# A change to a kernel

A Trainium2 kernel in Tile for eight cores. Each change is traced through the code before it is run; then its result is given, and at the end why.

## The kernel

This version passes the check below. Lines that stand in the diff are not repeated here, as marked.

~~~python
from concourse import mybir
import concourse.bass as bass
# ... lines 3 to 8 stand in the diff
N = 1024
T = 8
F = 64
E = 64
NHEAD = 8
HID = 128
NPAIR = 6
EPS = 1e-5
BIG = 1e30
def input_shard_spec():
    return {"x": (("core_a", "core_b", "hbm"), None, None)}
def kernel(tc, ins, outs):
    nc = tc.nc
    out = outs[0]
    v, s, g, pe = nc.vector, nc.scalar, nc.gpsimd, nc.tensor
    import contextlib
    with contextlib.ExitStack() as es:
        cp = es.enter_context(tc.sbuf_pool(name="const", bufs=1))
# ... lines 27 to 291 stand in the diff
                pe.matmul(ps[:, c * 512:(c + 1) * 512], lhsT=fcW2[64 * k:64 * k + 64, :],
                          rhs=prT[64 * k:64 * k + 64, c * 512:(c + 1) * 512], start=True, stop=True)
# ... lines 294 to 303 stand in the diff
        v.tensor_scalar(out=cg[:], in0=cg[:], scalar1=0.5, scalar2=0.5, op0=ALU.mult, op1=ALU.add)
        def layernorm(src, dst, wp):
            sm = wp.tile([128, T], F32, name="lnsum")
            v.tensor_reduce(out=sm[:], in_=src[:], axis=AX.X, op=ALU.add)
            v.tensor_scalar(out=sm[:], in0=sm[:], scalar1=1.0 / 64, scalar2=None, op0=ALU.mult)
            cen = wp.tile([128, T, 64], F32, name="lncen")
            v.tensor_tensor(out=cen[:], in0=src[:], in1=sm[:].unsqueeze(2).to_broadcast([128, T, 64]), op=ALU.subtract)
            sq = wp.tile([128, T, 64], F32, name="lnsq")
            s.activation(out=sq[:], in_=cen[:], func=ACT.Square)
            vr = wp.tile([128, T], F32, name="lnvar")
            v.tensor_reduce(out=vr[:], in_=sq[:], axis=AX.X, op=ALU.add)
            v.tensor_scalar(out=vr[:], in0=vr[:], scalar1=1.0 / 64, scalar2=EPS, op0=ALU.mult, op1=ALU.add)
            rs = wp.tile([128, T], F32, name="lnrs")
            g.tensor_tensor(out=rs[:], in0=vr[:], in1=halfneg[:], op=ALU.pow)
            v.tensor_tensor(out=dst, in0=cen[:], in1=rs[:].unsqueeze(2).to_broadcast([128, T, 64]), op=ALU.mult)
        dif = lp.tile([128, T, 64], F32, name="dif")
        v.tensor_tensor(out=dif[:], in0=pr[:, :, 1, :], in1=pr[:, :, 0, :], op=ALU.subtract)
        v.tensor_tensor(out=dif[:], in0=dif[:], in1=cg[:].unsqueeze(2).to_broadcast([128, T, 64]), op=ALU.mult)
        v.tensor_tensor(out=dif[:], in0=dif[:], in1=pr[:, :, 0, :], op=ALU.add)
        v.tensor_tensor(out=dif[:], in0=dif[:], in1=xn[:], op=ALU.add)
        x1 = cp.tile([128, T, 64], F32, name="x1")
# ... lines 325 to 332 stand in the diff
        s.copy(out=WhT[:], in_=ps[:])
        ps = big()
        for h in range(NHEAD):
# ... lines 336 to 342 stand in the diff
        s.copy(out=WhaT[:], in_=ps[:, :, 0:65])
        ps = big()
        for h in range(NHEAD):
            pe.matmul(ps[0:65, h * 64:(h + 1) * 64], lhsT=WhaT[:, h, :], rhs=Wo[:, h, :], start=True, stop=True)
        WW2 = cp.tile([65, NHEAD, 64], BF, name="WW2")
        s.activation(out=WW2[:], in_=ps[0:65, 0:512].rearrange("p (h f) -> p h f", h=NHEAD), func=ACT.Copy, scale=0.01)
# ... lines 349 to 370 stand in the diff
        for q in range(2):
# ... lines 372 to 417 stand in the diff
            an = wp.tile([128, 2, 4, 64], BF, name="an")
            v.tensor_tensor(out=an[:], in0=avv[:, :, :, 0:64],
                            in1=rZ[:, h, :].rearrange("p (q t) -> p q t", q=2).unsqueeze(3).to_broadcast([128, 2, 4, 64]), op=ALU.mult)
            ps = psU.tile([128, N], BF, name="U")
            transposes(ps, lambda t: an[:, t // 4, t % 4, :], 64)
            ava = avas[h % 2]
            v.tensor_copy(out=ava[0:64, :], in_=ps[0:64, :])
            cat = wp.tile([128, N], BF, name="cat")
            for c in range(2):
                cs = slice(c * 512, (c + 1) * 512)
                up = psU.tile([128, 512], F32, name="U")
                pe.matmul(up[:], lhsT=Wha[:, h, :], rhs=ava[:, cs], start=True, stop=True)
                v.tensor_scalar(out=cat[:, cs], in0=up[:], scalar1=0.0, scalar2=0.99, op0=ALU.max, op1=ALU.mult)
            for t in range(T):
                pe.matmul(hout[:, t, :], lhsT=cat[:, t * 128:(t + 1) * 128], rhs=Wo[:, h, :],
                          start=(h == 0 and t == 0), stop=False, skip_group_check=True)
                pe.matmul(hout[:, t, :], lhsT=ava[:, t * 128:(t + 1) * 128], rhs=WW2[:, h, :],
                          start=False, stop=(h == NHEAD - 1), skip_group_check=True)
        h2a = cp.tile([128, T, 67], BF, name="h2a")
        v.tensor_copy(out=h2a[:, :, 0:64], in_=hout[:])
        h2v = cp.tile([128, T, 65], BF, name="h2v")
        g.memset(h2v[:, :, 64:65], 1.0)
        g.tensor_copy(out=h2v[:, :, 0:64], in_=h2a[:, :, 0:64])
        sq = wp.tile([128, T, 64], F32, name="lnsq")
        s.activation(out=sq[:], in_=h2a[:, :, 0:64], func=ACT.Square)
        D2 = cp.tile([128, T], F32, name="D2")
# ... lines 444 to 450 stand in the diff
        Y2 = cp.tile([128, N], BF, name="Y2")
# ... lines 452 to 458 stand in the diff
        v.tensor_tensor(out=res[:].rearrange("p (q t) f -> p q t f", q=2), in0=opv[:, :, :, 0:64],
                        in1=rZ[:, NHEAD, :].rearrange("p (q t) -> p q t", q=2).unsqueeze(3).to_broadcast([128, 2, 4, 64]), op=ALU.mult)
        v.tensor_tensor(out=res[:], in0=res[:], in1=bo[:].unsqueeze(1).to_broadcast([128, T, 64]), op=ALU.add)
        v.scalar_tensor_tensor(out=res[:], in0=res[:], scalar=0.01, in1=res[:], op0=ALU.mult, op1=ALU.max)
        v.tensor_tensor(out=res[:], in0=res[:], in1=x1[:], op=ALU.add)
        mine = cp.tile([128, T * 64], BF, name="mine")
        layernorm(res, mine[:].rearrange("p (t f) -> p t f", t=T), wp)
        every_t = wp.tile([128, 8, T * 64], BF, name="every", bufs=1)
        every = every_t[:]
        with tc.collective(replica_groups=[list(range(8))], shared_outs=[every], sems=1) as cc:
            (recv,) = cc.sems
            inc = cc.remote_dma_broadcast_einops(every, mine[:], remote_sem=recv, repeat="R p f -> S p R f")
            cc.wait_inc(recv, inc, acquire=[every])
        nc.sync.dma_start(out=out[:, :, :].rearrange("r (p t) f -> p r (t f)", t=T), in_=every)
~~~

## The check

Each version is built for the chip and then run in the instruction-level simulator with its race detector on. The run must end, and the outputs must be finite and agree with the reference within bounds. A version can fail by a data race, a semaphore race, a deadlock, NaN or inf, wrong values, a read of memory that it has not written, or a refusal by the build. The simulator fills memory that was never written with NaN and refuses most reads of bytes that still belong to an earlier tile. Tile gives a tile its slot at its first write; tiles of one tag take their slots in the order in which the code first writes them, while other ready work may be reordered; a deadlock over slots is found when the kernel is built.

## Change 1, to the kernel above

~~~diff
--- before.py
+++ after.py
@@ -3,6 +3,7 @@
 F32 = mybir.dt.float32
 BF = mybir.dt.bfloat16
 U16 = mybir.dt.uint16
+I16 = mybir.dt.int16
 ALU = mybir.AluOpType
 ACT = mybir.ActivationFunctionType
 AX = mybir.AxisListType
@@ -27,265 +28,304 @@
         l0 = contextlib.ExitStack()
         lp = l0.enter_context(tc.sbuf_pool(name="l0", bufs=1))
         wp = l0.enter_context(tc.sbuf_pool(name="l0work", bufs=2))
-        psS = es.enter_context(tc.psum_pool(name="psS", bufs=2))
-        psH = es.enter_context(tc.psum_pool(name="psH", bufs=1))
-        psU = es.enter_context(tc.psum_pool(name="psU", bufs=1))
-        psA = es.enter_context(tc.psum_pool(name="psA", bufs=1))
-        def big():
-            return psS.tile([128, N], F32, name="S")
-        def acc():
-            return psA.tile([128, N], F32, name="A")
-        xn = cp.tile([128, T, F], BF, name="xn")
-        nc.sync.dma_start(out=xn[:], in_=ins["x"][0, :, :].rearrange("(p t) f -> p t f", t=T))
-        Hd = lp.tile([128, T, 2, E], BF, name="Hd")
-        Hsrc = ins["L0_gnn_H"][:, :].rearrange("(p t) e -> p t e", t=T)
-        nc.scalar.dma_start(out=Hd[:, :, 0, :], in_=Hsrc)
-        nc.scalar.dma_start(out=Hd[:, :, 1, :], in_=Hsrc)
-        WW = cp.tile([64, 128], BF, name="WW")
-        nc.sync.dma_start(out=WW[:, 0:64], in_=ins["L0_gnn_W"][:, :])
-        nc.sync.dma_start(out=WW[:, 64:128], in_=ins["L0_gnn_W_ind"][:, :])
-        a3 = cp.tile([64, 3], BF, name="a3")
+        p0 = l0.enter_context(tc.psum_pool(name="p0", bufs=1))
+        def big(dt=F32):
+            return p0.tile([128, N], dt, name="S", bufs=2)
+        def bank(shape=(128, 512), dt=F32):
+            return p0.tile(list(shape), dt, name="b", bufs=4)
+        ld = nc.sync.dma_start
+        Hn = lp.tile([128, T, E], BF, name="Hn")
+        ld(out=Hn[:], in_=ins["L0_gnn_H"][:, :].rearrange("(p t) e -> p t e", t=T))
+        xn = lp.tile([128, T, F], BF, name="xn")
+        nc.scalar.dma_start(out=xn[:], in_=ins["x"][0, :, :].rearrange("(p t) f -> p t f", t=T))
+        WW = lp.tile([64, 128], BF, name="WW")
+        ld(out=WW[:, 0:64], in_=ins["L0_gnn_W"][:, :])
+        nc.scalar.dma_start(out=WW[:, 64:128], in_=ins["L0_gnn_W_ind"][:, :])
+        a3 = lp.tile([64, 3], BF, name="a3")
         for i, k in enumerate(("a_node", "a_gn", "a_ge")):
-            nc.gpsimd.dma_start(out=a3[:, i:i + 1], in_=ins["L0_gnn_" + k][:].rearrange("(p o) -> p o", o=1))
-        fcW2 = cp.tile([128, HID], BF, name="fcW2")
-        nc.gpsimd.dma_start(out=fcW2[0:64, :], in_=ins["L0_gnn_fcW"][:, :])
-        nc.gpsimd.dma_start(out=fcW2[64:128, :], in_=ins["L0_gnn_fcW"][:, :])
-        fcb16 = cp.tile([128, 2], BF, name="fcb16")
-        nc.gpsimd.dma_start(out=fcb16[:, 0:1], in_=ins["L0_gnn_fcb"][:].rearrange("(p o) -> p o", o=1))
-        nc.gpsimd.dma_start(out=fcb16[:, 1:2], in_=ins["L0_gnn_av"][:].rearrange("(p o) -> p o", o=1))
+            ld(out=a3[:, i:i + 1], in_=ins["L0_gnn_" + k][:].rearrange("(p o) -> p o", o=1))
+        fcW2 = lp.tile([128, HID], BF, name="fcW2")
+        ld(out=fcW2[0:64, :], in_=ins["L0_gnn_fcW"][:, :])
+        ld(out=fcW2[64:128, :], in_=ins["L0_gnn_fcW"][:, :])
+        fcb16 = lp.tile([128, 2], BF, name="fcb16")
+        ld(out=fcb16[:, 0:1], in_=ins["L0_gnn_fcb"][:].rearrange("(p o) -> p o", o=1))
+        ld(out=fcb16[:, 1:2], in_=ins["L0_gnn_av"][:].rearrange("(p o) -> p o", o=1))
         adjn = lp.tile([128, T, N], BF, name="adjn")
         asrc = ins["adj"][:, :].rearrange("(p t) m -> p t m", t=T)
         for q in range(4):
-            (nc.sync if q % 2 else nc.scalar).dma_start(out=adjn[:, 2 * q:2 * q + 2, :], in_=asrc[:, 2 * q:2 * q + 2, :])
+            ld(out=adjn[:, 2 * q:2 * q + 2, :], in_=asrc[:, 2 * q:2 * q + 2, :])
         Wha = cp.tile([65, NHEAD, HID], BF, name="Wha")
-        nc.sync.dma_start(out=Wha[0:64, :, :], in_=ins["L1_gnn_Wh"][:, :, :].rearrange("h f d -> f h d"))
-        nc.sync.dma_start(out=Wha[64:65, :, :], in_=ins["L1_gnn_bh"][:, :].rearrange("(o h) d -> o h d", o=1))
+        ld(out=Wha[0:64, :, :], in_=ins["L1_gnn_Wh"][:, :, :].rearrange("h f d -> f h d"))
+        ld(out=Wha[64:65, :, :], in_=ins["L1_gnn_bh"][:, :].rearrange("(o h) d -> o h d", o=1))
         Wo = cp.tile([128, NHEAD, 64], BF, name="Wo")
-        nc.sync.dma_start(out=Wo[:], in_=ins["L1_gnn_W_out"][:, :].rearrange("(h d) c -> d h c", d=128))
+        ld(out=Wo[:], in_=ins["L1_gnn_W_out"][:, :].rearrange("(h d) c -> d h c", d=128))
         bo = cp.tile([128, 64], BF, name="bo")
-        nc.sync.dma_start(out=bo[:], in_=ins["L1_gnn_b_out"][:].partition_broadcast(128))
+        ld(out=bo[:], in_=ins["L1_gnn_b_out"][:].partition_broadcast(128))
         ident = cp.tile([128, 128], BF, name="ident")
         g.memset(ident[:], 0.0)
         g.affine_select(out=ident[:], in_=ident[:], compare_op=ALU.not_equal, fill=1.0, base=0,
                         pattern=[[-1, 128]], channel_multiplier=1)
-        blkI = cp.tile([128, 64], BF, name="blkI")
-        v.tensor_tensor(out=blkI[:], in0=ident[:, 0:64], in1=ident[:, 64:128], op=ALU.add)
-        oneb = cp.tile([128, 128], BF, name="oneb")
-        v.memset(oneb[:], 0.0)
-        v.memset(oneb[0:64, 0:64], 1.0)
-        v.memset(oneb[64:128, 64:128], 1.0)
-        tri = lp.tile([128, 128], BF, name="tri")
-        g.memset(tri[:], 1.0)
-        g.affine_select(out=tri[:], in_=tri[:], compare_op=ALU.is_ge, fill=0.0, base=0,
+        iok = lp.tile([128, 512], I16, name="iok")
+        g.iota(iok[:], pattern=[[1, 512]], base=0, channel_multiplier=0)
+        stri = lp.tile([128, 128], BF, name="stri")
+        g.memset(stri[:], 1.0)
+        g.affine_select(out=stri[:], in_=stri[:], compare_op=ALU.is_gt, fill=0.0, base=0,
                         pattern=[[1, 128]], channel_multiplier=-1)
-        v.memset(tri[0:64, 64:128], 0.0)
-        slot = lp.tile([128, NPAIR], F32, name="slot")
-        for p in range(NPAIR):
-            g.memset(slot[0:64, p:p + 1], float(2 * p + 1))
-            g.memset(slot[64:128, p:p + 1], float(2 * p + 2))
+        p1 = lp.tile([128, 1], F32, name="p1")
+        g.iota(p1[:], pattern=[[0, 1]], base=1, channel_multiplier=1, allow_small_or_imprecise_dtypes=True)
+        zer = lp.tile([128, T * E], BF, name="zer")
+        v.memset(zer[:], 0.0)
         halfneg = cp.tile([128, T], F32, name="halfneg")
         g.memset(halfneg[:], -0.5)
-        neg1 = cp.tile([128, 1], F32, name="neg1")
+        neg1 = lp.tile([128, 1], F32, name="neg1")
         g.memset(neg1[:], -1.0)
-        selD = cp.tile([64, NHEAD, 64], BF, name="selD")
+        selD = cp.tile([128, 4, 128], BF, name="selD")
         g.memset(selD[:], 0.0)
-        for h in range(NHEAD):
-            g.memset(selD[:, h, h:h + 1], -1.0)
-            g.memset(selD[:, h, 32 + h:33 + h], -1.0)
-        sel = cp.tile([128, NHEAD], BF, name="sel")
+        for j in range(4):
+            g.memset(selD[0:64, j, 64 + j:65 + j], -1.0)
+            g.memset(selD[64:128, j, j:j + 1], -1.0)
+        sel = cp.tile([128, 4], BF, name="sel")
         g.memset(sel[:], 0.0)
-        for b0 in (64, 96):
-            g.affine_select(out=sel[b0:b0 + 32, :], in_=sel[b0:b0 + 32, :], compare_op=ALU.not_equal, fill=1.0,
-                            base=0, pattern=[[-1, NHEAD]], channel_multiplier=1)
+        for b0 in (0, 64):
+            g.affine_select(out=sel[b0:b0 + 64, :], in_=sel[b0:b0 + 64, :], compare_op=ALU.not_equal, fill=1.0,
+                            base=0, pattern=[[-1, 4]], channel_multiplier=1)
         YT = cp.tile([128, NHEAD, N], BF, name="YT")
-        g.tensor_copy(out=YT[64:128, :, :], in_=sel[64:128, :].unsqueeze(2).to_broadcast([64, NHEAD, N]))
-        X = cp.tile([128, N], BF, name="X")
-        fcbav = cp.tile([128, 2], F32, name="fcbav")
+        for j in range(4):
+            g.tensor_copy(out=YT[64:128, 2 * j, :], in_=sel[64:128, j:j + 1].to_broadcast([64, N]))
+            g.tensor_copy(out=YT[0:64, 2 * j + 1, :], in_=sel[0:64, j:j + 1].to_broadcast([64, N]))
+        fcbav = lp.tile([128, 2], F32, name="fcbav")
         v.tensor_copy(out=fcbav[:], in_=fcb16[:])
-        avr = cp.tile([128, 128], BF, name="avr")
+        avr = lp.tile([128, 128], BF, name="avr")
         v.tensor_copy(out=avr[:], in_=fcb16[:, 1:2].to_broadcast([128, 128]))
         def transposes(dst, src_of_t, rows):
             for t in range(T):
                 pe.transpose(dst[0:rows, t * 128:(t + 1) * 128], src_of_t(t), ident[:])
-        ps = psS.tile([128, N], BF, name="S")
+        md = lp.tile([128, T, 2, E], BF, name="md")
+        v.tensor_scalar(out=md[:], in0=Hn[:].unsqueeze(2).to_broadcast([128, T, 2, E]), scalar1=0.0, scalar2=None, op0=ALU.is_gt)
+        m1 = lp.tile([128, T * E], BF, name="m1")
+        v.tensor_scalar(out=m1[:], in0=Hn[:].rearrange("p t e -> p (t e)"), scalar1=0.0, scalar2=None, op0=ALU.is_gt)
+        cs = lp.tile([128, T, E], F32, name="cs")
+        v.tensor_tensor_scan(out=cs[:].rearrange("p t e -> p (t e)"), data0=m1[:], data1=zer[:], initial=0.0, op0=ALU.add, op1=ALU.add)
+        r0 = lp.tile([128, T + 1], F32, name="r0")
+        g.memset(r0[:], 0.0)
+        v.tensor_copy(out=r0[:, 1:T + 1], in_=cs[:, :, E - 1])
+        deg = lp.tile([128, T], BF, name="deg")
+        v.tensor_tensor(out=deg[:], in0=r0[:, 1:T + 1], in1=r0[:, 0:T], op=ALU.subtract)
+        ps = bank()
+        pe.matmul(ps[:, 0:T], lhsT=stri[:], rhs=deg[:], start=True, stop=True)
+        hd = lp.tile([128, T], F32, name="hd")
+        v.tensor_scalar(out=hd[:], in0=deg[:], scalar1=0.5, scalar2=-0.5, op0=ALU.mult, op1=ALU.add)
+        off = lp.tile([128, T], F32, name="off")
+        v.tensor_copy(out=off[:], in_=ps[:, 0:T])
+        cen = lp.tile([128, T], F32, name="cen")
+        v.scalar_tensor_tensor(out=cen[:], in0=off[:], scalar=-1.0, in1=hd[:], op0=ALU.mult, op1=ALU.subtract)
+        pad = lp.tile([128, T], F32, name="pad")
+        v.tensor_tensor(out=pad[:], in0=off[:], in1=r0[:, 0:T], op=ALU.subtract)
+        SEL = lp.tile([128, T, 512], BF, name="SEL")
+        for t in range(T):
+            ab = wp.tile([128, 512], BF, name="ab")
+            s.activation(out=ab[:], in_=iok[:], func=ACT.Abs, bias=cen[:, t:t + 1])
+            v.tensor_scalar(out=SEL[:, t, :], in0=ab[:], scalar1=hd[:, t:t + 1], scalar2=None, op0=ALU.is_le)
+        v.tensor_tensor(out=cs[:], in0=cs[:], in1=pad[:].unsqueeze(2).to_broadcast([128, T, E]), op=ALU.add)
+        v.tensor_tensor(out=cs[:].rearrange("p t e -> p (t e)"), in0=cs[:].rearrange("p t e -> p (t e)"), in1=m1[:], op=ALU.mult)
+        pm = lp.tile([128, 4, T, E], BF, name="pm")
+        for j in range(4):
+            v.tensor_scalar(out=pm[:, j, :, :], in0=cs[:], scalar1=-128.0 * j, scalar2=None, op0=ALU.add)
+        ps = big(BF)
+        transposes(ps, lambda t: md[:, t, :, :].rearrange("p a e -> p (a e)"), 128)
+        negT = lp.tile([128, N], BF, name="negT")
+        v.tensor_scalar(out=negT[:], in0=ps[:], scalar1=1.0, scalar2=BIG, op0=ALU.subtract, op1=ALU.mult)
+        negn = lp.tile([128, T, E], BF, name="negn")
+        v.tensor_scalar(out=negn[:].rearrange("p t e -> p (t e)"), in0=m1[:], scalar1=1.0, scalar2=BIG, op0=ALU.subtract, op1=ALU.mult)
+        ps = big(BF)
         transposes(ps, lambda t: xn[:, t, :], 64)
         xT = lp.tile([64, N], BF, name="xT")
-        v.tensor_copy(out=xT[:], in_=ps[0:64, :])
-        md = lp.tile([128, T, 2, E], BF, name="md")
-        v.tensor_scalar(out=md[:], in0=Hd[:], scalar1=0.0, scalar2=None, op0=ALU.is_gt)
-        ps = psS.tile([128, N], BF, name="S")
-        transposes(ps, lambda t: md[:, t, :, :].rearrange("p a e -> p (a e)"), 128)
-        mT = lp.tile([128, N], BF, name="mT")
-        v.tensor_copy(out=mT[:], in_=ps[:])
-        negT = lp.tile([128, N], BF, name="negT")
-        v.tensor_scalar(out=negT[:], in0=mT[:], scalar1=1.0, scalar2=BIG, op0=ALU.subtract, op1=ALU.mult)
-        negn = lp.tile([128, T, E], BF, name="negn")
-        g.tensor_scalar(out=negn[:], in0=md[:, :, 0, :], scalar1=-1.0, scalar2=BIG, op0=ALU.add, op1=ALU.mult)
-        ps = big()
-        for c in range(2):
-            pe.matmul(ps[:, c * 512:(c + 1) * 512], lhsT=tri[:], rhs=mT[:, c * 512:(c + 1) * 512], start=True, stop=True)
-        rk = lp.tile([128, N], BF, name="rk")
-        v.tensor_tensor(out=rk[:], in0=ps[:], in1=mT[:], op=ALU.mult)
-        OH = []
-        for p in range(NPAIR):
-            o = lp.tile([128, N], BF, name=f"OH{p}")
-            v.tensor_scalar(out=o[:], in0=rk[:], scalar1=slot[:, p:p + 1], scalar2=None, op0=ALU.is_equal)
-            OH.append(o)
-        ps = psS.tile([128, N], BF, name="S")
+        s.copy(out=xT[:], in_=ps[0:64, :])
+        ps = bank((128, 512), BF)
         pe.transpose(ps[0:64, 0:64], WW[:, 0:64], ident[0:64, 0:64])
         WT = lp.tile([64, 64], BF, name="WT")
         v.tensor_copy(out=WT[:], in_=ps[0:64, 0:64])
-        ps = big()
+        ps = bank()
         pe.matmul(ps[0:64, 0:2], lhsT=WT[:], rhs=a3[:, 0:2], start=True, stop=True)
-        wan = lp.tile([64, 2, 128], BF, name="wan")
-        v.tensor_copy(out=wan[:], in_=ps[0:64, 0:2].unsqueeze(2).to_broadcast([64, 2, 128]))
-        ps = big()
-        psv = ps[:].rearrange("p (t f) -> p t f", t=T)
-        for t in range(T):
-            pe.matmul(psv[:, t, :], lhsT=xT[:, t * 128:(t + 1) * 128], rhs=WW[:], start=True, stop=True)
-        hn = lp.tile([128, T, 64], BF, name="hn")
-        v.tensor_copy(out=hn[:], in_=psv[:, :, 0:64])
-        xin = lp.tile([128, T, 65], BF, name="xin")
-        g.memset(xin[:, :, 64:65], 1.0)
-        s.copy(out=xin[:, :, 0:64], in_=psv[:, :, 64:128])
+        wan = lp.tile([64, 128], BF, name="wan")
+        v.tensor_copy(out=wan[:], in_=ps[0:64, 0:1].to_broadcast([64, 128]))
+        W3 = lp.tile([64, 130], BF, name="W3")
+        g.tensor_copy(out=W3[:, 0:128], in_=WW[:])
+        v.tensor_copy(out=W3[:, 128:129], in_=ps[0:64, 1:2])
         ps = big()
         for c in range(2):
-            pe.matmul(ps[:, c * 512:(c + 1) * 512], lhsT=wan[:, 0, :], rhs=xT[:, c * 512:(c + 1) * 512], start=True, stop=True)
+            pe.matmul(ps[:, c * 512:(c + 1) * 512], lhsT=wan[:], rhs=xT[:, c * 512:(c + 1) * 512], start=True, stop=True)
         sl = lp.tile([128, N], F32, name="sl")
         s.activation(out=sl[:], in_=ps[:], func=ACT.Relu, scale=0.8)
         v.scalar_tensor_tensor(out=sl[:], in0=ps[:], scalar=0.2, in1=sl[:], op0=ALU.mult, op1=ALU.add)
-        lg = sl
         mx = lp.tile([128, 1], F32, name="mx")
-        v.tensor_tensor_reduce(out=lg[:], in0=sl[:], in1=negT[:], scale=1.0, scalar=-3e38, op0=ALU.add, op1=ALU.max, accum_out=mx[:])
+        v.tensor_tensor_reduce(out=sl[:], in0=sl[:], in1=negT[:], scale=1.0, scalar=-3e38, op0=ALU.add, op1=ALU.max, accum_out=mx[:])
         nmx = lp.tile([128, 1], F32, name="nmx")
         v.tensor_scalar(out=nmx[:], in0=mx[:], scalar1=-1.0, scalar2=None, op0=ALU.mult)
         al = lp.tile([128, N], BF, name="al")
         Ze = lp.tile([128, 1], F32, name="Ze")
-        s.activation(out=al[:], in_=lg[:], func=ACT.Exp, bias=nmx[:], accum_out=Ze[:])
+        s.activation(out=al[:], in_=sl[:], func=ACT.Exp, bias=nmx[:], accum_out=Ze[:])
         rZe = lp.tile([128, 1], F32, name="rZe")
         v.reciprocal(out=rZe[:], in_=Ze[:])
-        ps = psS.tile([128, N], BF, name="S")
+        hn = lp.tile([128, T, 66], BF, name="hn")
+        xin = lp.tile([128, T, 65], BF, name="xin")
+        g.memset(xin[:, :, 64:65], 1.0)
+        for q in range(4):
+            ps = bank()
+            psv = ps[:, 0:258].rearrange("p (t f) -> p t f", t=2)
+            for k in range(2):
+                t = 2 * q + k
+                pe.matmul(psv[:, k, :], lhsT=xT[:, t * 128:(t + 1) * 128], rhs=W3[:, 0:129], start=True, stop=True)
+            tq = slice(2 * q, 2 * q + 2)
+            v.tensor_copy(out=hn[:, tq, 0:64], in_=psv[:, :, 0:64])
+            v.tensor_copy(out=hn[:, tq, 64:65], in_=psv[:, :, 128:129])
+            v.tensor_tensor(out=hn[:, tq, 65:66], in0=psv[:, :, 128:129], in1=hn[:, tq, 64:65], op=ALU.subtract)
+            s.copy(out=xin[:, tq, 0:64], in_=psv[:, :, 64:128])
+        ps = big(BF)
         transposes(ps, lambda t: al[:, t * 128:(t + 1) * 128], 128)
         alT = lp.tile([128, N], BF, name="alT")
         v.tensor_copy(out=alT[:], in_=ps[:])
-        ps = big()
-        wdup = lp.tile([64, 128], BF, name="wdup")
-        g.tensor_copy(out=wdup[:, 0:64], in_=WW[:, 0:64])
-        g.tensor_copy(out=wdup[:, 64:128], in_=WW[:, 0:64])
-        for c in range(2):
-            pe.matmul(ps[:, c * 512:(c + 1) * 512], lhsT=wdup[:], rhs=xT[:, c * 512:(c + 1) * 512], start=True, stop=True)
-        hT = lp.tile([128, N], BF, name="hT")
-        s.copy(out=hT[:], in_=ps[:])
-        ps = big()
+        ps = bank()
         for t in range(T):
-            pe.matmul(ps[:, 0:64], lhsT=alT[:, t * 128:(t + 1) * 128], rhs=hn[:, t, :], start=(t == 0), stop=(t == T - 1))
-        agg = lp.tile([128, 128], BF, name="agg")
-        v.tensor_scalar(out=agg[:], in0=ps[:, 0:64].unsqueeze(1).to_broadcast([128, 2, 64]), scalar1=rZe[:], scalar2=None, op0=ALU.mult)
-        aggm = lp.tile([128, 128], BF, name="aggm")
-        v.scalar_tensor_tensor(out=aggm[:], in0=agg[:], scalar=-1.0, in1=oneb[:], op0=ALU.mult, op1=ALU.mult)
-        aggp = lp.tile([128, 128], BF, name="aggp")
-        v.scalar_tensor_tensor(out=aggp[:], in0=agg[:], scalar=1.0, in1=oneb[:], op0=ALU.add, op1=ALU.mult)
-        aggd = lp.tile([128, 128], BF, name="aggd")
-        v.tensor_tensor(out=aggd[:], in0=agg[:], in1=oneb[:], op=ALU.mult)
-        ps = psS.tile([128, N], BF, name="S")
-        pe.transpose(ps[:, 0:128], agg[:], ident[:])
+            pe.matmul(ps[:, 0:64], lhsT=alT[:, t * 128:(t + 1) * 128], rhs=hn[:, t, 0:64], start=(t == 0), stop=(t == T - 1))
+        agg = lp.tile([128, 64], BF, name="agg")
+        v.tensor_scalar(out=agg[:], in0=ps[:, 0:64], scalar1=rZe[:], scalar2=None, op0=ALU.mult)
+        aggm = lp.tile([128, 66], BF, name="aggm")
+        g.tensor_scalar(out=aggm[:, 0:64], in0=agg[:], scalar1=-1.0, scalar2=0.0, op0=ALU.mult, op1=ALU.add)
+        ps = bank((128, 512), BF)
+        pe.transpose(ps[0:64, 0:128], agg[:], ident[:])
         agT = lp.tile([64, 128], BF, name="agT")
         v.tensor_copy(out=agT[:], in_=ps[0:64, 0:128])
-        ps = big()
+        ps = bank()
         pe.matmul(ps[:, 0:1], lhsT=agT[:], rhs=a3[:, 2:3], start=True, stop=True)
-        aeh = lp.tile([128, 1], F32, name="aeh")
-        v.tensor_scalar(out=aeh[:], in0=ps[:, 0:1], scalar1=0.5, scalar2=None, op0=ALU.mult)
+        v.tensor_copy(out=aggm[:, 64:65], in_=ps[:, 0:1])
+        v.tensor_tensor(out=aggm[:, 65:66], in0=ps[:, 0:1], in1=aggm[:, 64:65], op=ALU.subtract)
         ea = lp.tile([64, 64], F32, name="ea")
         s.activation(out=ea[:], in_=agT[:, 0:64], func=ACT.Exp)
         v.tensor_scalar(out=ea[:], in0=ea[:], scalar1=1.0, scalar2=-1.0, op0=ALU.min, op1=ALU.add)
         heT = lp.tile([64, 64], BF, name="heT")
         v.tensor_tensor(out=heT[:], in0=ea[:], in1=agT[:, 0:64], op=ALU.max)
-        ps = big()
+        ps = bank()
         pe.matmul(ps[:, 0:64], lhsT=fcW2[0:64, :], rhs=heT[:], start=True, stop=True)
-        the = lp.tile([128, 64], BF, name="the")
-        s.activation(out=the[:], in_=ps[:, 0:64], func=ACT.Tanh, bias=fcbav[:, 0:1])
-        ps = big()
-        pe.matmul(ps[:, 0:64], lhsT=avr[:], rhs=the[:], start=True, stop=True)
+        the = lp.tile([128, 128], BF, name="the")
+        s.activation(out=the[:, 0:64], in_=ps[:, 0:64], func=ACT.Tanh, bias=fcbav[:, 0:1])
+        g.tensor_copy(out=the[:, 64:128], in_=the[:, 0:64])
+        ps = bank()
+        pe.matmul(ps[:, 0:64], lhsT=avr[:], rhs=the[:, 0:64], start=True, stop=True)
+        pe.matmul(ps[:, 64:65], lhsT=the[:], rhs=fcb16[:, 1:2], start=True, stop=True)
         seb = lp.tile([128, 64], F32, name="seb")
         v.tensor_copy(out=seb[:], in_=ps[:, 0:64])
+        set2 = lp.tile([128, 2], BF, name="set2")
+        v.tensor_copy(out=set2[:, 0:1], in_=ps[:, 64:65])
+        v.tensor_tensor(out=set2[:, 1:2], in0=ps[:, 64:65], in1=set2[:, 0:1], op=ALU.subtract)
         l2 = lp.tile([128, T, E], F32, name="l2")
         v.tensor_tensor(out=l2[:], in0=negn[:], in1=seb[:].unsqueeze(1).to_broadcast([128, T, E]), op=ALU.add)
         m2 = lp.tile([128, T], F32, name="m2")
-        v.tensor_reduce(out=m2[:], in_=l2[:], axis=AX.X, op=ALU.max)
-        v.tensor_tensor(out=l2[:], in0=l2[:], in1=m2[:].unsqueeze(2).to_broadcast([128, T, E]), op=ALU.subtract)
-        s.activation(out=l2[:], in_=l2[:], func=ACT.Exp)
-        z2 = lp.tile([128, T], F32, name="z2")
-        v.tensor_reduce(out=z2[:], in_=l2[:], axis=AX.X, op=ALU.add)
-        v.reciprocal(out=z2[:], in_=z2[:])
-        cd = lp.tile([128, T, 2, E], BF, name="cd")
-        v.tensor_tensor(out=cd[:, :, 0, :], in0=l2[:], in1=z2[:].unsqueeze(2).to_broadcast([128, T, E]), op=ALU.mult)
-        g.tensor_copy(out=cd[:, :, 1, :], in_=cd[:, :, 0, :])
-        ps = psS.tile([128, N], BF, name="S")
-        transposes(ps, lambda t: cd[:, t, :, :].rearrange("p a e -> p (a e)"), 128)
-        cT = lp.tile([128, N], BF, name="cT")
-        v.tensor_copy(out=cT[:], in_=ps[:])
-        ps = big()
-        for c in range(2):
-            pe.matmul(ps[:, c * 512:(c + 1) * 512], lhsT=wan[:, 1, :], rhs=xT[:, c * 512:(c + 1) * 512], start=True, stop=True)
-        bT = lp.tile([128, N], BF, name="bT")
-        s.activation(out=bT[:], in_=ps[:], func=ACT.Tanh, bias=aeh[:], scale=0.5)
-        v.tensor_scalar(out=bT[:], in0=bT[:], scalar1=0.5, scalar2=0.5, op0=ALU.mult, op1=ALU.add)
+        v.tensor_reduce(out=m2[:], in_=l2[:], axis=AX.X, op=ALU.max, negate=True)
+        mxt = lp.tile([128, T, 2], BF, name="mxt")
+        v.tensor_copy(out=mxt[:, :, 0], in_=m2[:])
+        v.tensor_tensor(out=mxt[:, :, 1], in0=m2[:], in1=mxt[:, :, 0], op=ALU.subtract)
+        NQ = 4 * T
+        SET = lp.tile([128, NQ, E], BF, name="SET")
+        for t in range(0, T, 2):
+            ps = bank((128, 8, E))
+            for k in range(8):
+                tt, j = t + k // 4, k % 4
+                pe.matmul(ps[:, k, :], lhsT=SEL[:, tt, j * 128:(j + 1) * 128], rhs=pm[:, j, tt, :], start=True, stop=True)
+            v.tensor_scalar(out=SET[:, 4 * t:4 * t + 8, :], in0=ps[:], scalar1=p1[:], scalar2=None, op0=ALU.is_equal)
+        SEE = lp.tile([128, NQ // 2, 128], BF, name="SEE")
+        for r in range(2):
+            ps = big(BF)
+            for k in range(8):
+                q2 = 8 * r + k
+                pe.transpose(ps[:, k * 128:(k + 1) * 128], SET[:, 2 * q2:2 * q2 + 2, :].rearrange("p a e -> p (a e)"), ident[:])
+            v.tensor_copy(out=SEE[:, 8 * r:8 * r + 8, :].rearrange("p a e -> p (a e)"), in_=ps[:])
+        SNT = lp.tile([128, NQ, 128], BF, name="SNT")
+        for r in range(4):
+            ps = big(BF)
+            for k in range(8):
+                q = 8 * r + k
+                pe.transpose(ps[:, k * 128:(k + 1) * 128], SEL[:, q // 4, (q % 4) * 128:(q % 4 + 1) * 128], ident[:])
+            s.copy(out=SNT[:, 8 * r:8 * r + 8, :].rearrange("p a e -> p (a e)"), in_=ps[:])
+        def gather_n(dst, q, rhs, start, stop):
+            pe.matmul(dst, lhsT=SEL[:, q // 4, (q % 4) * 128:(q % 4 + 1) * 128], rhs=rhs, start=start, stop=stop)
+        def gather_e(dst, q, table, start, stop):
+            r = 64 * (q % 2)
+            pe.matmul(dst, lhsT=SEE[r:r + 64, q // 2, :], rhs=table[r:r + 64, :], start=start, stop=stop)
+        agp = lp.tile([128, 64], BF, name="agp")
+        g.tensor_scalar(out=agp[:], in0=agg[:], scalar1=1.0, scalar2=1.0, op0=ALU.mult, op1=ALU.add)
+        w = lp.tile([128, NQ], F32, name="w")
+        wps = bank((128, NQ, 2))
+        for q in range(NQ):
+            gather_n(wps[:, q, :], q, mxt[:, q // 4, :], True, False)
+            gather_e(wps[:, q, :], q, set2, False, True)
+        wl = lp.tile([128, NQ, 2], F32, name="wl")
+        v.tensor_copy(out=wl[:], in_=wps[:])
+        v.tensor_tensor(out=w[:], in0=wl[:, :, 0], in1=wl[:, :, 1], op=ALU.add)
+        s.activation(out=w[:], in_=w[:], func=ACT.Exp)
+        WU = lp.tile([128, NQ, 65], BF, name="WU")
+        g.tensor_copy(out=WU[:, :, 64], in_=w[:])
+        CH = 7
+        for q0 in range(0, NQ, CH):
+            n = min(CH, NQ - q0)
+            d = bank((128, n, 66))
+            z = bank((128, n, 64))
+            for k in range(n):
+                gather_n(d[:, k, :], q0 + k, hn[:, (q0 + k) // 4, :], True, False)
+                gather_e(d[:, k, :], q0 + k, aggm, False, True)
+            bt = wp.tile([128, n, 2], F32, name="bt")
+            v.tensor_copy(out=bt[:], in_=d[:, :, 64:66])
+            be = wp.tile([128, n], F32, name="be")
+            v.tensor_tensor(out=be[:], in0=bt[:, :, 0], in1=bt[:, :, 1], op=ALU.add)
+            s.activation(out=be[:], in_=be[:], func=ACT.Tanh, scale=0.5)
+            v.tensor_scalar(out=be[:], in0=be[:], scalar1=0.5, scalar2=0.5, op0=ALU.mult, op1=ALU.add)
+            tt = wp.tile([128, n, 64], BF, name="tt")
+            v.tensor_tensor(out=tt[:], in0=d[:, :, 0:64], in1=be[:].unsqueeze(2).to_broadcast([128, n, 64]), op=ALU.mult)
+            for k in range(n):
+                r = 64 * ((q0 + k) % 2)
+                pe.matmul(z[:, k, :], lhsT=SEE[r:r + 64, (q0 + k) // 2, :], rhs=agp[r:r + 64, :], start=(k == 0), stop=False, skip_group_check=True)
+            pe.matmul(z[:].rearrange("p a f -> p (a f)"), lhsT=ident[:], rhs=tt[:].rearrange("p a f -> p (a f)"), start=False, stop=True, skip_group_check=True)
+            ez = wp.tile([128, n, 64], BF, name="ez")
+            s.activation(out=ez[:], in_=z[:], func=ACT.Exp, bias=neg1[:])
+            u = wp.tile([128, n, 64], BF, name="u")
+            v.scalar_tensor_tensor(out=u[:], in0=ez[:], scalar=1.0, in1=z[:], op0=ALU.min, op1=ALU.max)
+            g.tensor_tensor(out=WU[:, q0:q0 + n, 0:64], in0=u[:], in1=w[:, q0:q0 + n].unsqueeze(2).to_broadcast([128, n, 64]), op=ALU.mult)
+        gp = big()
+        gpv = gp[:].rearrange("p (q c) -> p q c", q=2)[:, :, 0:260].rearrange("p q (t f) -> p q t f", t=4)
+        for q in range(NQ):
+            t = q // 4
+            pe.matmul(gpv[:, t // 4, t % 4, :], lhsT=SNT[:, q, :], rhs=WU[:, q, :], start=(q % 16 == 0), stop=(q % 4 == 3), skip_group_check=True)
         adjT = lp.tile([128, T, N], BF, name="adjT")
         mask = cp.tile([128, T, N], BF, name="mask")
+        mand = cp.tile([128, T, N], U16, name="mand")
         for i in range(T):
-            ps = psS.tile([128, N], BF, name="S")
+            ps = big(BF)
             for t in range(T):
                 pe.transpose(ps[:, t * 128:(t + 1) * 128], adjn[:, t, i::T], ident[:])
             s.copy(out=adjT[:, i, :], in_=ps[:])
+            v.tensor_scalar(out=mand[:, i, :], in0=adjT[:, i, :], scalar1=0.0, scalar2=65535.0, op0=ALU.not_equal, op1=ALU.mult)
             v.tensor_scalar(out=mask[:, i, :], in0=adjT[:, i, :], scalar1=0.0, scalar2=-BIG, op0=ALU.is_equal, op1=ALU.mult)
-        gps = psA.tile([128, T, 64], F32, name="A")
-        for p in range(NPAIR):
-            R1 = wp.tile([128, N], BF, name="R1")
-            v.tensor_tensor(out=R1[:], in0=OH[p][:], in1=bT[:], op=ALU.mult)
-            R3 = wp.tile([128, N], BF, name="R3")
-            v.tensor_tensor(out=R3[:], in0=OH[p][:], in1=cT[:], op=ALU.mult)
-            for c in range(2):
-                cs = slice(c * 512, (c + 1) * 512)
-                b1 = psS.tile([128, 512], F32, name="S")
-                pe.matmul(b1[:], lhsT=oneb[:], rhs=R1[:, cs], start=True, stop=True)
-                tt = wp.tile([128, 512], BF, name="tt")
-                v.tensor_tensor(out=tt[:], in0=b1[:], in1=hT[:, cs], op=ALU.mult)
-                zp = psS.tile([128, 512], F32, name="S")
-                pe.matmul(zp[:], lhsT=aggd[:], rhs=OH[p][:, cs], start=True, stop=False)
-                pe.matmul(zp[:], lhsT=oneb[:], rhs=OH[p][:, cs], start=False, stop=False)
-                pe.matmul(zp[:], lhsT=aggm[:], rhs=R1[:, cs], start=False, stop=False)
-                pe.matmul(zp[:], lhsT=ident[:], rhs=tt[:], start=False, stop=True)
-                ez = wp.tile([128, 512], BF, name="ez")
-                s.activation(out=ez[:], in_=zp[:], func=ACT.Exp, bias=neg1[:])
-                u = wp.tile([128, 512], BF, name="u")
-                v.scalar_tensor_tensor(out=u[:], in0=ez[:], scalar=1.0, in1=zp[:], op0=ALU.min, op1=ALU.max)
-                cb = psS.tile([128, 512], F32, name="S")
-                pe.matmul(cb[:], lhsT=oneb[:], rhs=R3[:, cs], start=True, stop=True)
-                y = wp.tile([128, 512], BF, name="y")
-                v.tensor_tensor(out=y[:], in0=cb[:], in1=u[:], op=ALU.mult)
-                for k in range(4):
-                    t = c * 4 + k
-                    pe.matmul(gps[:, t, :], lhsT=y[:, k * 128:(k + 1) * 128], rhs=blkI[:],
-                              start=(p == 0 and t == 0), stop=(p == NPAIR - 1), skip_group_check=True)
-        pr = lp.tile([128, T, 2, 64], BF, name="pr")
-        v.tensor_scalar(out=pr[:, :, 1, :], in0=gps[:], scalar1=-1.0, scalar2=None, op0=ALU.add)
-        ip = [psS.tile([128, 4, 65], F32, name="S") for _ in range(2)]
+        ip = big()
+        ipv = ip[:].rearrange("p (q c) -> p q c", q=2)[:, :, 0:260].rearrange("p q (t f) -> p q t f", t=4)
         for i in range(T):
             for t in range(T):
-                pe.matmul(ip[t // 4][:, t % 4, :], lhsT=adjT[:, i, t * 128:(t + 1) * 128], rhs=xin[:, i, :],
+                pe.matmul(ipv[:, t // 4, t % 4, :], lhsT=adjT[:, i, t * 128:(t + 1) * 128], rhs=xin[:, i, :],
                           start=(i == 0 and t % 4 == 0), stop=(i == T - 1), skip_group_check=True)
-        rdeg = lp.tile([128, T], F32, name="rdeg")
-        for q in range(2):
-            v.tensor_scalar(out=rdeg[:, 4 * q:4 * q + 4], in0=ip[q][:, :, 64], scalar1=1.0, scalar2=None, op0=ALU.max)
-        v.reciprocal(out=rdeg[:], in_=rdeg[:])
-        for q in range(2):
-            v.tensor_tensor(out=pr[:, 4 * q:4 * q + 4, 0, :], in0=ip[q][:, :, 0:64],
-                            in1=rdeg[:, 4 * q:4 * q + 4].unsqueeze(2).to_broadcast([128, 4, 64]), op=ALU.mult)
-        ps = psS.tile([128, N], BF, name="S")
+        rdg = lp.tile([128, 2, 2, 4], F32, name="rdg")
+        v.tensor_copy(out=rdg[:, 0, :, :], in_=gpv[:, :, :, 64])
+        v.tensor_scalar(out=rdg[:, 1, :, :], in0=ipv[:, :, :, 64], scalar1=1.0, scalar2=None, op0=ALU.max)
+        v.reciprocal(out=rdg[:], in_=rdg[:])
+        pr = lp.tile([128, T, 2, 64], BF, name="pr")
+        prv = pr[:].rearrange("p (q t) a f -> p q t a f", q=2)
+        gt = lp.tile([128, 2, 4, 64], F32, name="gt")
+        v.tensor_tensor(out=prv[:, :, :, 0, :], in0=ipv[:, :, :, 0:64], in1=rdg[:, 1, :, :].unsqueeze(3).to_broadcast([128, 2, 4, 64]), op=ALU.mult)
+        v.tensor_tensor(out=gt[:], in0=gpv[:, :, :, 0:64], in1=rdg[:, 0, :, :].unsqueeze(3).to_broadcast([128, 2, 4, 64]), op=ALU.mult)
+        v.tensor_scalar(out=prv[:, :, :, 1, :], in0=gt[:], scalar1=-1.0, scalar2=None, op0=ALU.add)
+        ps = big(BF)
         transposes(ps, lambda t: pr[:, t, :, :].rearrange("p a f -> p (a f)"), 128)
         prT = lp.tile([128, N], BF, name="prT")
         v.tensor_copy(out=prT[:], in_=ps[:])
-        sc = acc()
+        sc = bank((128, 2, T))
         for k in range(2):
             ps = big()
             for c in range(2):
@@ -294,10 +334,10 @@
             th = wp.tile([128, N], BF, name="th")
             s.activation(out=th[:], in_=ps[:], func=ACT.Tanh, bias=fcbav[:, 0:1])
             for t in range(T):
-                pe.matmul(sc[:, k * T + t:k * T + t + 1], lhsT=th[:, t * 128:(t + 1) * 128], rhs=fcb16[:, 1:2],
+                pe.matmul(sc[:, k, t:t + 1], lhsT=th[:, t * 128:(t + 1) * 128], rhs=fcb16[:, 1:2],
                           start=(k == 0 and t == 0), stop=(k == 1 and t == T - 1), skip_group_check=True)
         c2 = lp.tile([128, 2, T], F32, name="c2")
-        v.tensor_copy(out=c2[:], in_=sc[:, 0:2 * T].rearrange("p (k t) -> p k t", k=2))
+        v.tensor_copy(out=c2[:], in_=sc[:])
         cg = lp.tile([128, T], F32, name="cg")
         v.tensor_tensor(out=cg[:], in0=c2[:, 1, :], in1=c2[:, 0, :], op=ALU.subtract)
         s.activation(out=cg[:], in_=cg[:], func=ACT.Tanh, scale=0.5)
@@ -325,8 +365,16 @@
         layernorm(dif, x1[:], wp)
         l0.close()
         wp = es.enter_context(tc.sbuf_pool(name="work", bufs=2, reuse_waits="tile"))
+        psS = es.enter_context(tc.psum_pool(name="psS", bufs=2, reuse_waits="tile"))
+        psA = es.enter_context(tc.psum_pool(name="psA", bufs=1, reuse_waits="tile"))
+        psH = es.enter_context(tc.psum_pool(name="psH", bufs=1, reuse_waits="tile"))
+        psU = es.enter_context(tc.psum_pool(name="psU", bufs=1, reuse_waits="tile"))
+        def big():
+            return psS.tile([128, N], F32, name="S")
+        def acc():
+            return psA.tile([128, N], F32, name="A")
         pb = es.enter_context(tc.sbuf_pool(name="ptile", bufs=3, reuse_waits="tile"))
-        ps = psS.tile([128, NHEAD, 64], BF, name="S")
+        ps = psU.tile([128, NHEAD, 64], BF, name="U")
         for h in range(NHEAD):
             pe.transpose(ps[:, h, :], Wha[0:64, h, :], ident[0:64, 0:64])
         WhT = cp.tile([128, NHEAD, 64], BF, name="WhT")
@@ -336,7 +384,7 @@
             pe.matmul(ps[0:64, h * 64:(h + 1) * 64], lhsT=WhT[:, h, :], rhs=WhT[:, h, :], start=True, stop=True)
         G = cp.tile([64, NHEAD, 64], BF, name="G")
         s.copy(out=G[:], in_=ps[0:64, 0:512].rearrange("p (h f) -> p h f", h=NHEAD))
-        ps = psS.tile([128, NHEAD, 66], BF, name="S")
+        ps = psU.tile([128, NHEAD, 66], BF, name="U")
         WhaT = cp.tile([128, NHEAD, 65], BF, name="WhaT")
         for h in range(NHEAD):
             pe.transpose(ps[:, h, 0:65], Wha[:, h, :], ident[0:65, 0:65])
@@ -349,22 +397,36 @@
         xa = cp.tile([128, T, 65], BF, name="xa")
         g.memset(xa[:, :, 64:65], 1.0)
         v.tensor_copy(out=xa[:, :, 0:64], in_=x1[:])
-        ps = psS.tile([128, N], BF, name="S")
-        transposes(ps, lambda t: xa[:, t, 0:64], 64)
-        v.tensor_copy(out=X[0:64, :], in_=ps[0:64, :])
-        Dp = acc()
-        for h in range(NHEAD):
-            ps = big()
-            for c in range(2):
-                pe.matmul(ps[0:64, c * 512:(c + 1) * 512], lhsT=G[:, h, :], rhs=X[0:64, c * 512:(c + 1) * 512], start=True, stop=True)
-            s.copy(out=YT[0:64, h, :], in_=ps[0:64, :])
-            pd = wp.tile([64, N], BF, name="pd")
-            v.tensor_tensor(out=pd[:], in0=X[0:64, :], in1=YT[0:64, h, :], op=ALU.mult)
-            for c in range(2):
-                pe.matmul(Dp[64:128, c * 512:(c + 1) * 512], lhsT=selD[:, h, :], rhs=pd[:, c * 512:(c + 1) * 512],
-                          start=(h == 0), stop=(h == NHEAD - 1))
-        v.tensor_copy(out=X[64:128, :], in_=Dp[64:128, :])
-        v.tensor_tensor(out=X[96:128, :], in0=Dp[96:128, :], in1=X[96:128, :], op=ALU.subtract)
+        xd = cp.tile([128, T, 2, 64], BF, name="xd")
+        g.tensor_copy(out=xd[:], in_=xa[:, :, 0:64].unsqueeze(2).to_broadcast([128, T, 2, 64]))
+        ps = psU.tile([128, N], BF, name="U")
+        transposes(ps, lambda t: xd[:, t, :, :].rearrange("p a f -> p (a f)"), 128)
+        XD = cp.tile([128, N], BF, name="XD")
+        v.tensor_copy(out=XD[:], in_=ps[:])
+        XE, XO = [], []
+        for k in range(2):
+            xe = cp.tile([128, N], BF, name=f"xe{k}")
+            xo = cp.tile([128, N], BF, name=f"xo{k}")
+            (s.copy if k == 0 else g.tensor_copy)(out=xe[0:64, :], in_=XD[0:64, :])
+            (s.copy if k == 0 else g.tensor_copy)(out=xo[64:128, :], in_=XD[64:128, :])
+            XE.append(xe)
+            XO.append(xo)
+        for st, pairs in enumerate(((0,), (1, 2, 3))):
+            Dp = acc()
+            for j in pairs:
+                ps = big()
+                for c in range(2):
+                    pe.matmul(ps[:, c * 512:(c + 1) * 512], lhsT=G[:, 2 * j:2 * j + 2, :].rearrange("p a f -> p (a f)"),
+                              rhs=XD[0:64, c * 512:(c + 1) * 512], start=True, stop=True)
+                pd = wp.tile([128, N], BF, name="pd")
+                v.tensor_tensor(out=pd[:], in0=ps[:], in1=XD[:], op=ALU.mult)
+                s.copy(out=YT[0:64, 2 * j, :], in_=ps[0:64, :])
+                s.copy(out=YT[64:128, 2 * j + 1, :], in_=ps[64:128, :])
+                for c in range(2):
+                    pe.matmul(Dp[:, c * 512:(c + 1) * 512], lhsT=selD[:, j, :], rhs=pd[:, c * 512:(c + 1) * 512],
+                              start=(j == pairs[0]), stop=(j == pairs[-1]))
+            s.copy(out=XE[st][64:128, :], in_=Dp[64:128, :])
+            v.tensor_copy(out=XO[st][0:64, :], in_=Dp[0:64, :])
         Zn = cp.tile([128, NHEAD + 1, T], F32, name="Zn")
         rZ = cp.tile([128, NHEAD + 1, T], F32, name="rZ")
         avas = []
@@ -372,46 +434,30 @@
             t_ = cp.tile([65, N], BF, name=f"ava{q}")
             g.memset(t_[64:65, :], 1.0)
             avas.append(t_)
-        def attention(lhs, rhs, K, vals, av, order):
+        def attention(lhs, rhs, K, vals, av, guard):
             avv = av[:].rearrange("p (q c) -> p q c", q=2)[:, :, 0:260].rearrange("p q (t f) -> p q t f", t=4)
-            first = [True, True]
-            n_done = 0
-            def use(i, pt):
-                nonlocal n_done
-                n_done += 1
+            for i in range(T):
+                sp = big()
+                for c in range(2):
+                    cs = slice(c * 512, (c + 1) * 512)
+                    pe.matmul(sp[:, cs], lhsT=lhs[0:K, i * 128:(i + 1) * 128], rhs=rhs[0:K, cs], start=True, stop=True)
+                pt = pb.tile([128, N], BF, name="pt")
+                if guard:
+                    lm = wp.tile([128, N], F32, name="lm")
+                    v.scalar_tensor_tensor(out=lm[:], in0=sp[:], scalar=80.0, in1=mask[:, i, :], op0=ALU.min, op1=ALU.add)
+                    s.activation(out=pt[:], in_=lm[:], func=ACT.Exp)
+                else:
+                    pe_ = pb.tile([128, N], BF, name="pe")
+                    s.activation(out=pe_[:], in_=sp[:], func=ACT.Exp)
+                    v.tensor_tensor(out=pt[:].bitcast(U16), in0=pe_[:].bitcast(U16), in1=mand[:, i, :], op=ALU.bitwise_and)
                 for t in range(T):
                     pe.matmul(avv[:, t // 4, t % 4, :], lhsT=pt[:, t * 128:(t + 1) * 128], rhs=vals[:, i, :],
-                              start=first[t // 4], stop=(n_done == T), skip_group_check=True)
-                    first[t // 4] = False
-            for kind, tiles in order:
-                if kind == "pe":
-                    (i,) = tiles
-                    sp = big()
-                    for c in range(2):
-                        cs = slice(c * 512, (c + 1) * 512)
-                        pe.matmul(sp[:, cs], lhsT=lhs[0:K, i * 128:(i + 1) * 128], rhs=rhs[0:K, cs], start=True, stop=False)
-                        pe.matmul(sp[:, cs], lhsT=ident[:], rhs=mask[:, i, cs], start=False, stop=True)
-                    pt = pb.tile([128, N], BF, name="pt")
-                    s.activation(out=pt[:], in_=sp[:], func=ACT.Exp)
-                    use(i, pt)
-                else:
-                    lm = wp.tile([128, len(tiles), N], F32, name="lm")
-                    for k, i in enumerate(tiles):
-                        sp = big()
-                        for c in range(2):
-                            cs = slice(c * 512, (c + 1) * 512)
-                            pe.matmul(sp[:, cs], lhsT=lhs[0:K, i * 128:(i + 1) * 128], rhs=rhs[0:K, cs], start=True, stop=True)
-                        v.tensor_tensor(out=lm[:, k, :], in0=sp[:], in1=mask[:, i, :], op=ALU.add)
-                    pt2 = pb.tile([128, len(tiles), N], BF, name="pt2")
-                    s.activation(out=pt2[:], in_=lm[:], func=ACT.Exp)
-                    for k, i in enumerate(tiles):
-                        use(i, pt2[:, k, :])
+                              start=(i == 0 and t % 4 == 0), stop=(i == T - 1), skip_group_check=True)
             return avv
-        ORDER = [("dve", (0, 1)), ("pe", (2,)), ("pe", (3,)), ("dve", (4, 5)), ("pe", (6,)), ("pe", (7,))]
         hout = psH.tile([128, T, 64], F32, name="hout")
         for h in range(NHEAD):
             av = acc()
-            avv = attention(YT[:, h, :], X, 128, xa, av, ORDER)
+            avv = attention(YT[:, h, :], (XO if h % 2 else XE)[0 if h < 2 else 1], 128, xa, av, False)
             zv = Zn[:, h, :].rearrange("p (q t) -> p q t", q=2)
             v.tensor_copy(out=zv, in_=avv[:, :, :, 64])
             v.reciprocal(out=rZ[:, h, :], in_=Zn[:, h, :])
@@ -444,7 +490,7 @@
         v.tensor_reduce(out=D2[:], in_=sq[:], axis=AX.X, op=ALU.add, negate=True)
         v.tensor_copy(out=h2a[:, :, 64], in_=D2[:])
         v.tensor_tensor(out=h2a[:, :, 65], in0=D2[:], in1=h2a[:, :, 64], op=ALU.subtract)
-        ps = psS.tile([128, N], BF, name="S")
+        ps = psU.tile([128, N], BF, name="U")
         transposes(ps, lambda t: h2a[:, t, 0:66], 66)
         X2 = cp.tile([66, N], BF, name="X2")
         v.tensor_copy(out=X2[:], in_=ps[0:66, :])
@@ -452,7 +498,7 @@
         g.memset(Y2[64:128, :], 1.0)
         s.copy(out=Y2[0:64, :], in_=ps[0:64, :])
         op = acc()
-        opv = attention(Y2, X2, 66, h2v, op, ORDER)
+        opv = attention(Y2, X2, 66, h2v, op, True)
         res = cp.tile([128, T, 64], F32, name="res")
         v.tensor_copy(out=Zn[:, NHEAD, :].rearrange("p (q t) -> p q t", q=2), in_=opv[:, :, :, 64])
         v.reciprocal(out=rZ[:, NHEAD, :], in_=Zn[:, NHEAD, :])
~~~

### Trace

1. Hunks in diff order.
   - Header: adds `I16`.
   - First layer (old lines 27 to 291): PSUM pool `p0` with tags `S` (2 slots) and `b` (4 slots). New tiles include `SEL`, `pm`, `SET`, `SEE`, `SNT`, `WU` and `mand`. The pair loop becomes a gather over 32 blocks of 128 slots. `selD`, `sel` and `YT` are relaid.
   - Score: `sc` moves to a `b` bank.
   - After `l0.close()`: pools `psS`, `psA`, `psH`, `psU`; two transposes move to tag `U`.
   - Head setup: `xd`, `XD`, `XE`, `XO`; heads are processed in pairs.
   - Attention: mask by `bitwise_and`, or a guarded add for the last call; `ORDER` goes.
   - Tail: one transpose moves to `U`, and the last call passes `True`.

2. PSUM space. `S` is 1024 fp32 = 4 KiB = 2 banks, times 2 = 4 banks; `b` is 4 banks; total 8. The widest `b` tile is `(128, 7, 66)`, 1848 B, within 2048. After the close: `psS` 4, `psA` 2, `psH` 1, `psU` 1, again 8. Both fit exactly.

3. Slot deadlock? `gp = big()` holds one `S` slot while the adjacency loop passes eight `big(BF)` tiles through the other; each is read by `s.copy` and freed. `ip` then takes that slot. Both are read before `pr` is ready, and the next `big(BF)` transposes `pr`. In the chunk loop `d` and `z` use two `b` slots each trip, with 4 available, and `tt` needs only `d`. `sc` is one slot. No cycle.

4. SBUF, in bytes per partition, padded to 32.
   - Pool `cp`: `YT`, `mask`, `mand` 49152; `xe`/`xo` 8192; `ava` 4096; `Wha`, `x1`, `xd`, `XD`, `X2`, `Y2`, `res` 14336; `Wo`, `selD`, `WhT`, `G`, `WW2`, `mine` 6144; `WhaT`, `xa`, `h2v` 3168; `h2a` 1088; `Zn`, `rZ` 576; small tiles 480. Sum 87232.
   - Pool `lp`: `adjn`, `adjT` 32768; `SEL`, `SNT` 16384; `SET`, `SEE`, `pm`, `sl` 16384; `WU` 4160; eleven 2 KiB tiles (`md`, `cs`, `negT`, `xT`, `al`, `alT`, `l2`, `pr`, `gt`, `prT`, `dif`) 22528; six 1 KiB tiles 6144; `hn`, `xin` 2112; the rest about 4.4 KB. Sum 104896.
   - `l0work`: `ab` 1024, three of 896, `th` 2048, `lncen` and `lnsq` 4096, small 192, total 10048, twice 20096.
   - Total 212224 against 224 KiB less 16 KiB, about 212800. It fits by about 600 B. This is tight, and a further reservation above that margin would turn it into a refusal, but none is visible.

5. Slot numbering. `SEL` compares |k − off − (deg−1)/2| with (deg−1)/2. For off = 5, deg = 3: hd = 1, k = 5, 6, 7 pass. Degree 0 gives hd = −0.5 and selects nothing. BF16 rounding of large distances in `ab` cannot pull them under a small hd. `pm` for k in block j holds off + rank − 128j, within 1 to 128 when it is selected, exact in BF16; `p1` is k − 128j + 1. Masked entries are −128j, never positive. The scheme closes, given at most 512 edges per t and no node without an edge (then `rdg` would be 1/0); the input generator is left out.

6. Unfilled slots: `SEL` column and `SEE` column are zero, so `w` = exp(0) = 1 and the value is finite; `SNT` drops it. No NaN arises. Every column read of `hn`, `aggm`, `set2` is written: `hn` 0:64, 64, 65; `W3` is read to 129 and column 128 is written.

7. Accumulation flags. In `wps` and `d`, each region runs `start=True` then `start=False` before the next start. The Trainium skill, on PSUM, says a first matmul clears bits and not data, so finished regions keep their sums. In `z` only k = 0 starts; regions 1 to 6 find clear bits and overwrite, then the `ident` matmul adds over all 448 columns. In `gp`, q = 0 and q = 16 start the two banks. The sums are right arithmetically.

8. Is the engine placement of the `z` writes safe? The lines are `r = 64 * ((q0 + k) % 2)` and `pe.matmul(z[:, k, :], lhsT=SEE[r:r + 64, (q0 + k) // 2, :], rhs=agp[r:r + 64, :], ...)`. First chunk q0 = 0: k = 0 reads partitions 0:64, k = 1 reads 64:128, k = 2 reads 0:64, and so on to k = 6. A 64-row operand at 0 or 64 is a row tile of the array; the Trainium skill's page on TensorE derives the row position from the operands' start partition and lets different row groups run concurrently. All seven write 128 partitions of the one bank of `z`, 64 columns each.

9. Does anything separate k from k + 1? No matmul of 128 rows stands between them in this loop; their output columns are disjoint, and both are on TensorE, so only queue order remains. The Trainium skill on PSUM states that different row tiles may not access one bank at the same time, that software must order them, and that such writes from one tiling mode raise the collision from 4 fp32 columns up; here there are 64. Middle chunk q0 = 14 behaves alike; last chunk q0 = 28, n = 4, still gives 0, 64, 0, 64. The suspicion stands.

10. Do the other 64-row matmuls share it? In `d` and `wps`, `gather_n` with 128 rows stands between each pair of `gather_e`, so two opposite row tiles are never adjacent. The score loop with `fcW2[64 * k:...]` takes a fresh `big()` for each k, hence different banks. Only `z` has direct neighbours on opposite row tiles.

11. Second layer. `selD[0:64, j, 64+j]` and `selD[64:128, j, j]` put −D of head 2j in row 64+j and of 2j+1 in row j of `Dp`. `XE[st][64:128]` and `XO[st][0:64]` take those rows; `YT` carries ones at the matching rows. Heads 0 and 1 use set 0, the others set 1, as `[0 if h < 2 else 1]` says. The dropped low half of D is a per-query shift, common to numerator and `Zn`, so it cancels.

12. Mask. `mand` is 0 or 65535, stored as U16; AND with the BF16 bits keeps or zeroes the exponentials. The last call uses `min` 80 and then adds −1e30, so it stays finite. `V` operands take one PSUM input at most: `ps` with `XD`, `sp` with `mask`, `z` with `ez`. Legal.

13. Weighing. Slots, flags, indices and values close. The SBUF total closes by about 600 B. The open fault is in step 9: consecutive row-tile writes into the bank of `z` on every chunk with nothing between them but queue order. The forecast is a PSUM bank conflict in the `z` loop, reported as a data race; the doubt is whether the detector models it.

Verdict before the run: it fails with a data race (chance of passing: 45 in 100).

### Result

The version failed with a data race.

~~~text
concourse.bass_interp.WorkerRaceCondition: Worker process crashed during simulation: 1 (exit code 1), 2 (exit code 1), 3 (exit code 1), 4 (exit code 1), 5 (exit code 1), 6 (exit code 1), 7 (exit code 1), 8 (exit code 1)
Worker 1 raised bass_rust.PsumBankConflict: PSUM bank conflict (core 0): PE WRITE(b_481) and the earlier PE WRITE(b_481) both use PSUM bank 1, partitions 0-31, and nothing orders them: the earlier instruction is PE instruction #218 and engine PE is only synchronized with PE instructions through #180. PSUM collision: two Tensor Engine matmuls from different row tiles (stationary operands at SBUF partitions 0 and 64, tiling mode 64x128) write the same PSUM bank quadrant (partitions 0-127 and 0-127) without ordering. The PE array runs different row tiles of one tiling mode concurrently; on trn2 t [cut]
Prior Instruction I-483 :  PE Matmult out=[dt.float32@b_481_set:[[64, 128], [1, 2]]] in=[dt.bfloat16@set2_365_set:[[2, 64], [1, 2]], dt.bfloat16@SEE_416_set:[[2048, 64], [1, 128]]] start_tensor_calc=False stop_tensor_calc=True tile_size=(64, 128) tile_position=(0, 0) ldweights=False  layer=timed_kernel
Current Instruction I-485 :  PE Matmult out=[dt.float32@b_481_set+2:[[64, 128], [1, 2]]] in=[dt.bfloat16@set2_365_set+128:[[2, 64], [1, 2]], dt.bfloat16@SEE_416_set+131072:[[2048, 64], [1, 128]]] start_tensor_calc=False stop_tensor_calc=True tile_size=(64, 128) tile_position=(64, 0) ldweights=False  layer=timed_kernel
Prior Instruction Traceback:
File "kernel.py", line 261, in kernel
gather_e(wps[:, q, :], q, set2, False, True)
File "kernel.py", line 254, in gather_e
pe.matmul(dst, lhsT=SEE[r:r + 64, q // 2, :], rhs=table[r:r + 64, :], start=start, stop=stop)
~~~

## Why change 1 failed

Another version passed the same check. Against the failing version:

~~~diff
--- before.py
+++ after.py
@@ -248,31 +248,41 @@
                 pe.transpose(ps[:, k * 128:(k + 1) * 128], SEL[:, q // 4, (q % 4) * 128:(q % 4 + 1) * 128], ident[:])
             s.copy(out=SNT[:, 8 * r:8 * r + 8, :].rearrange("p a e -> p (a e)"), in_=ps[:])
         def gather_n(dst, q, rhs, start, stop):
-            pe.matmul(dst, lhsT=SEL[:, q // 4, (q % 4) * 128:(q % 4 + 1) * 128], rhs=rhs, start=start, stop=stop)
+            pe.matmul(dst, lhsT=SEL[:, q // 4, (q % 4) * 128:(q % 4 + 1) * 128], rhs=rhs, start=start, stop=stop, skip_group_check=True)
         def gather_e(dst, q, table, start, stop):
-            r = 64 * (q % 2)
-            pe.matmul(dst, lhsT=SEE[r:r + 64, q // 2, :], rhs=table[r:r + 64, :], start=start, stop=stop)
+            pe.matmul(dst, lhsT=SEE[:, q // 2, :], rhs=table[:], start=start, stop=stop, skip_group_check=True)
+        def blockdiag(name, src, c):
+            bd = lp.tile([128, 2, c], BF, name=name)
+            v.memset(bd[:], 0.0)
+            v.tensor_copy(out=bd[0:64, 0, :], in_=src[0:64, :])
+            v.tensor_copy(out=bd[64:128, 1, :], in_=src[64:128, :])
+            return bd
         agp = lp.tile([128, 64], BF, name="agp")
         g.tensor_scalar(out=agp[:], in0=agg[:], scalar1=1.0, scalar2=1.0, op0=ALU.mult, op1=ALU.add)
         w = lp.tile([128, NQ], F32, name="w")
         wps = bank((128, NQ, 2))
-        for q in range(NQ):
-            gather_n(wps[:, q, :], q, mxt[:, q // 4, :], True, False)
-            gather_e(wps[:, q, :], q, set2, False, True)
+        bset = blockdiag("bset", set2, 2)
+        for q in range(0, NQ, 2):
+            for k in range(2):
+                gather_n(wps[:, q + k, :], q + k, mxt[:, q // 4, :], q + k == 0, False)
+            gather_e(wps[:, q:q + 2, :], q, bset, False, q == NQ - 2)
         wl = lp.tile([128, NQ, 2], F32, name="wl")
         v.tensor_copy(out=wl[:], in_=wps[:])
         v.tensor_tensor(out=w[:], in0=wl[:, :, 0], in1=wl[:, :, 1], op=ALU.add)
         s.activation(out=w[:], in_=w[:], func=ACT.Exp)
         WU = lp.tile([128, NQ, 65], BF, name="WU")
         g.tensor_copy(out=WU[:, :, 64], in_=w[:])
-        CH = 7
+        CH = 6
+        baggm = blockdiag("baggm", aggm, 66)
+        bagp = blockdiag("bagp", agp, 64)
         for q0 in range(0, NQ, CH):
             n = min(CH, NQ - q0)
             d = bank((128, n, 66))
             z = bank((128, n, 64))
-            for k in range(n):
-                gather_n(d[:, k, :], q0 + k, hn[:, (q0 + k) // 4, :], True, False)
-                gather_e(d[:, k, :], q0 + k, aggm, False, True)
+            for k in range(0, n, 2):
+                for kk in range(2):
+                    gather_n(d[:, k + kk, :], q0 + k + kk, hn[:, (q0 + k) // 4, :], k + kk == 0, False)
+                gather_e(d[:, k:k + 2, :], q0 + k, baggm, False, k == n - 2)
             bt = wp.tile([128, n, 2], F32, name="bt")
             v.tensor_copy(out=bt[:], in_=d[:, :, 64:66])
             be = wp.tile([128, n], F32, name="be")
@@ -281,9 +291,8 @@
             v.tensor_scalar(out=be[:], in0=be[:], scalar1=0.5, scalar2=0.5, op0=ALU.mult, op1=ALU.add)
             tt = wp.tile([128, n, 64], BF, name="tt")
             v.tensor_tensor(out=tt[:], in0=d[:, :, 0:64], in1=be[:].unsqueeze(2).to_broadcast([128, n, 64]), op=ALU.mult)
-            for k in range(n):
-                r = 64 * ((q0 + k) % 2)
-                pe.matmul(z[:, k, :], lhsT=SEE[r:r + 64, (q0 + k) // 2, :], rhs=agp[r:r + 64, :], start=(k == 0), stop=False, skip_group_check=True)
+            for k in range(0, n, 2):
+                gather_e(z[:, k:k + 2, :], q0 + k, bagp, k == 0, False)
             pe.matmul(z[:].rearrange("p a f -> p (a f)"), lhsT=ident[:], rhs=tt[:].rearrange("p a f -> p (a f)"), start=False, stop=True, skip_group_check=True)
             ez = wp.tile([128, n, 64], BF, name="ez")
             s.activation(out=ez[:], in_=z[:], func=ACT.Exp, bias=neg1[:])
~~~

`r = 64 * (q % 2)` gives `gather_e` a 64-row stationary operand at partition 0 for even q and at 64 for odd q. Those are two row tiles of mode 64x128, and all of `wps` lies in one bank.

I-483 is the q = 0 call, writing two columns at offset 0. I-485 is the q = 1 call, writing two columns at offset 2. Columns are disjoint, but the bank and partitions are the same. The full-row `gather_n` for q = 1 is issued between them; the checker does not take it as ordering, nor queue order.

The message and the Trainium skill's PSUM page give the deciding rule: different row tiles may not write one bank concurrently, and software must order them.

The repair's `blockdiag` and `lhsT=SEE[:, q // 2, :]` use all 128 rows and fill two slots per matmul, so no row tiles remain in `wps`, `d` or `z`. That is a cure. `CH = 6` keeps the pairs whole; one start per bank stops a second clear from losing partial sums.

Whether an intervening full-row matmul separates row tiles on a chip is left open here, so harm from the reported pair is unclear. The `z` loop has none between its writes and would be harmed by the measured rule (not run).

The trace in hindsight. The mechanism was right, the reported place wrong: steps 8 and 9 decided it, naming `z`, while the run stopped earlier, in `wps`.

Step 10 concludes falsely: "Only `z` has direct neighbours on opposite row tiles" holds for the order of the code, but it served to clear `d` and `wps`, on the guess that an intervening `gather_n` orders them; the message names I-483 and I-485 in `wps`. Step 13 repeats it with "conflict in the `z` loop".

Step 2 is false: "The widest `b` tile is `(128, 7, 66)`, 1848 B"; `bank((128, 8, E))` and the default shape take 2048 B, which still fits one bank.

The result settles that the detector models row tiles; the build reached simulation, so space and slots held. The passing version lacks the `z` fault too.

To carry over. When a change slices a matmul's stationary operand to 64 rows at alternating start partitions, check whether both row tiles write the same PSUM bank, and do not count a full-row matmul between them as ordering for the checker.
